# A change to a kernel

A Trainium2 kernel in Tile. Each change is traced through the code before it is run; then its result is given, and at the end why.

## The inputs

The reference program's inputs, by name, type and shape:

~~~text
x: float32 [16, 100, 256]
ctx_1024: float32 [16, 361, 256]
mask_Bx1x1xS2_ff1: float32 [16, 1, 1, 361]
L0_xattn_wq: float32 [256, 256]
L0_xattn_bq: float32 [256]
L0_xattn_wk: float32 [256, 256]
L0_xattn_bk: float32 [256]
L0_xattn_wv: float32 [256, 256]
L0_xattn_bv: float32 [256]
L0_xattn_wo: float32 [256, 256]
L0_xattn_bo: float32 [256]
L0_ffn_norm_g: float32 [256]
L0_ffn_norm_b: float32 [256]
L0_ffn_slot_g: float32 [256]
L0_ffn_slot_b: float32 [256]
L0_ffn_scale: float32 [1]
L0_ffn_slot_embeds: float32 [16, 64, 256]
L0_ffn_Wg: float32 [16, 256, 512]
L0_ffn_bg: float32 [16, 512]
L0_ffn_Wu: float32 [16, 256, 512]
L0_ffn_bu: float32 [16, 512]
L0_ffn_Wd: float32 [16, 512, 256]
L0_ffn_bd: float32 [16, 256]
~~~

## The kernel

This version passes the check below. Parts that the changes do not touch are left out, as marked.

~~~python
from collections import deque
from contextlib import ExitStack
import concourse.bass as bass
import concourse.tile as tile
from concourse import mybir
from concourse._compat import with_exitstack
from concourse.masks import make_identity
F32 = mybir.dt.float32
AF = mybir.ActivationFunctionType
ALU = mybir.AluOpType
AX = mybir.AxisListType
PSUM = bass.MemoryType.PSUM
DRAM = bass.MemoryType.DRAM
B, N, D = 16, 100, 256
H, HD = 16, 16
S2 = 361
KC = 120
E, S, F = 16, 64, 512
ES = E * S
P = 128
KD = D // P
FC = F // P
GROUPS = (2, 2, 4, 4, 4)
QE = 4
NQ = E // QE
EPS = 1e-5
NEVER = float("inf")
SLACK = 0.6
MASK_DMA = 5.0
COLD = 7.0
HOP = 0.12
class Clock:
    def __init__(self, banks):
        self.t = {"PE": 0.0, "DVE": 0.0, "ACT": 0.0, "POOL": 0.0}
        self.table = None
        self.banks = deque([0.0] * banks)
    def run(self, engine, dur, *after):
        start = max(self.t[engine], *after, 0.0)
        if engine == "PE" and start < COLD:
            dur *= 2.0
        self.t[engine] = start + dur
        return start + dur + HOP
    def pe(self, cols, *after):
        return self.run("PE", cols * 0.00167, *after)
    def psum_dve(self, cols, *after):
        return self.run("DVE", 0.13 + cols * 0.0011, *after)
    def copy(self, cols, *after):
        return self.run("ACT", 0.14 + cols * 0.00088, *after)
    def act(self, table, cols, *after):
        dur = 0.15 + cols * 0.00096
        if table != self.table:
            self.table = table
            dur += 1.28
        return self.run("ACT", dur, *after)
    def bank(self):
        return self.banks.popleft()
    def free(self, t):
        self.banks.append(t)
    def bank_ready(self, n):
        return max(list(self.banks)[:n], default=0.0)
class Task:
    def __init__(self, gen, clock, at_once=1):
        self.gen, self.clock, self.done = gen, clock, False
        self.kind, self.at_once = gen.__name__, at_once
        self.step()
    def step(self):
        try:
            self.when, self.banks, *rest = next(self.gen)
            self.needs = rest[0] if rest else (0.5, 0.5, 0.5)
        except StopIteration:
            self.done = True
    def ready(self):
        t = self.when() if callable(self.when) else self.when
        return max(t, self.clock.bank_ready(self.banks))
@with_exitstack
def xattn_ffn_kernel(
# ... lines 77 to 81 left out
    wq: bass.AP,
    bq: bass.AP,
    wk: bass.AP,
    bk: bass.AP,
    wv: bass.AP,
    bv: bass.AP,
    wo: bass.AP,
    bo: bass.AP,
# ... lines 90 to 102 left out
):
    nc = tc.nc
    ctx.enter_context(tc.manual_schedule())
    ck = Clock(4)
    const = ctx.enter_context(tc.tile_pool(name="const", bufs=1))
    dram = ctx.enter_context(tc.tile_pool(name="dram", bufs=1, space=DRAM))
    two = ctx.enter_context(tc.tile_pool(name="two", bufs=2))
    ps_at = ctx.enter_context(tc.tile_pool(name="ps_at", bufs=1, space=PSUM))
    at_all = ps_at.tile([P, 4, 512], F32, name="at")
    ps_mm = ctx.enter_context(tc.tile_pool(name="ps_mm", bufs=4, space=PSUM))
    def mm_tile(name):
        return ps_mm.tile([P, 512], F32, tag="mm", name=name)
    starts = [sum(GROUPS[:g]) for g in range(len(GROUPS))]
    NG = max(GROUPS)
    accs, x_t = {}, {}
    def load_x(g):
        accs[g] = two.tile([N, NG, D], F32, tag="acc", name="acc", bufs=3)
        step = 2 if g else 1
        for i in range(0, GROUPS[g], step):
            b = starts[g] + i
            nc.sync.dma_start(
                accs[g][:, i : i + step, :], x[b : b + step].rearrange("b n d -> n b d")
            )
            if b == 0:
                load_kv(0)
        x_t[g] = ck.t["PE"] + 7.0 if g else 3.9
    loads, kv_t = {}, {}
    def load_kv(b):
        c_sb = two.tile([P, 3, D], F32, tag="c_sb", name="c_sb")
        nc.sync.dma_start(c_sb[:KC, 0:2, :], kv[b, : 2 * KC].rearrange("(c p) d -> p c d", p=KC))
        nc.sync.dma_start(c_sb[: S2 - 2 * KC, 2, :], kv[b, 2 * KC :])
        loads[b] = c_sb
        kv_t[b] = ck.t["PE"] + 6.0 if b else 5.4
    w_sb = {}
    def load_w(name, w, queue=nc.scalar):
        w_sb[name] = const.tile([P, KD, D], F32, name=name)
        queue.dma_start(w_sb[name], w.rearrange("(k p) o -> p k o", p=P))
    ident = const.tile([P, P], F32, name="ident")
    make_identity(nc, ident)
    neghalf = const.tile([P, 8], F32, name="neghalf")
    nc.gpsimd.memset(neghalf, -0.5)
    RING = 5 * QE * NG * P
    ring = const.tile([P, RING], F32, name="ring")
    se = ring[:, : ES // P * D].rearrange("p (c d) -> p c d", d=D)
    mrow = ring[:B, ES // P * D : ES // P * D + S2]
    mrow_d = dram.tile([B, S2], F32, name="mrow_d")
    NPAR = 8 + E * FC
    at = ES // P * D + S2 + 3
    par1 = ring[:NPAR, at : at + P]
    par2 = ring[: E * FC, at + P : at + 2 * P]
    pattern = ring[:, at + 2 * P : at + 3 * P]
    assert at + 3 * P <= QE * NQ * GROUPS[0] * P
    mask0 = two.tile([P, 4, 3 * N], F32, tag="aT", name="mask0")
    mask0 = mask0.rearrange("p r n -> p (r n)")[:, :S2]
    nc.vector.memset(mask0, 0.0)
    MAXROW, MASKROW = (16, 0), (17, 1)
    load_x(0)
    nc.scalar.dma_start(mrow, mask.rearrange("b i j k -> (b i j) k"))
    nc.scalar.dma_start(
        mask0.rearrange("(r c) s -> r c s", c=32)[:, MASKROW[0], :],
        mask[0].rearrange("i j k -> (i j) k").to_broadcast([4, S2]),
    )
    load_w("wk", wk)
    para = const.tile([4, P], F32, name="para")
    for i, v in enumerate((bq, bk)):
        nc.scalar.dma_start(para[2 * i : 2 * i + 2, :], v.rearrange("(a p) -> a p", p=P))
    nc.scalar.activation(two.tile([P, 8], F32, tag="rstd", name="warm"), neghalf, AF.Exp)
    load_w("wq", wq, nc.sync)
    load_w("wv", wv, nc.sync)
    bcs = {}
    def load_bc(name, v):
        bcs[name] = const.tile([P, D], F32, name=name + "_bc")
        nc.gpsimd.dma_start(bcs[name], v.partition_broadcast(P))
    load_bc("bv", bv)
    sc_bc = const.tile([P, 1], F32, name="sc_bc")
    def late_parameters():
        for i, v in enumerate((slot_g, slot_b, norm_g, norm_b)):
            nc.gpsimd.dma_start(par1[2 * i : 2 * i + 2, :], v.rearrange("(a p) -> a p", p=P))
        nc.gpsimd.dma_start(par1[8:NPAR, :], bg.rearrange("e (a p) -> (e a) p", p=P))
        nc.gpsimd.dma_start(par2, bu.rearrange("e (a p) -> (e a) p", p=P))
        nc.gpsimd.dma_start(sc_bc, scale.partition_broadcast(P))
    idv = ident.rearrange("p (j c) -> p j c", c=32)
    sel = const.tile([P, 2], F32, name="sel")
    e_max = const.tile([P, 2], F32, name="e_max")
    e_mask = const.tile([P, 2], F32, name="e_mask")
    for par in range(2):
        nc.vector.tensor_reduce(
            sel[:, par : par + 1], idv[:, :, 16 * par : 16 * par + 16], AX.XY, ALU.add
        )
        for t, row in ((e_max, MAXROW[par]), (e_mask, MASKROW[par])):
            nc.vector.tensor_reduce(t[:, par : par + 1], idv[:, :, row : row + 1], AX.XY, ALU.add)
    hm = const.tile([P, 2], F32, name="hm")
    nc.vector.tensor_scalar_mul(hm, sel, HD**-0.5)
    mxps = []
    for par in range(2):
        mp = const.tile([N, P], F32, name=f"mxp{par}")
        nc.vector.memset(mp, 0.0)
        mxps.append(mp)
    def value_pads(vp, engine=nc.vector):
        vp = vp.rearrange("p (c x k w) -> p c x k w", c=3, k=4, w=HD)
        for c in range(3):
            engine.memset(vp[:, c, :, 1:3, :], 0.0)
            engine.memset(vp[:, c, :, 1:3, 0:1], 1.0)
        return vp
    vpads = []
    def pads_work():
        for i in range(2):
            vpads.append(
                value_pads(const.tile([P, 3 * H * 32], F32, name=f"vpad{i}"), nc.gpsimd)
            )
            ck.run("POOL", 2.6)
            if i == 0:
                late_parameters()
                ck.run("POOL", 3.6)
    early_kT, early_vpads = [], []
    def early_work():
        at = QE * NQ * GROUPS[0] * P
        for i in range(2):
            yield 17.0, 0, (0.0, 0.0, 0.0)
            early_vpads.append(value_pads(ring[:, at : at + 3 * H * 32], nc.gpsimd))
            ck.run("POOL", 3.0)
            at += 3 * H * 32
            n = KD * 2 * S2
            early_kT.append(ring[:, at : at + n].rearrange("p (k t s) -> p k t s", k=KD, t=2))
            at += n
        assert at <= RING
    wo_sb = const.tile([P, KD, D], F32, name="wo_sb")
    bo_bc = const.tile([P, D], F32, name="bo_bc")
    ones = const.tile([P, P], F32, name="ones")
    nc.vector.memset(ones, 1.0)
    def late_loads():
        nc.vector.tensor_scalar(mrow, mrow, -1.0, 1e9, ALU.add, ALU.mult)
        ck.run("DVE", 0.35)
        nc.sync.dma_start(mrow_d, mrow)
        load_kv(1)
        nc.sync.dma_start(wo_sb, wo.rearrange("(k p) o -> p k o", p=P))
        nc.sync.dma_start(bo_bc, bo.partition_broadcast(P))
    parT = const.tile([P, NPAR + E * FC], F32, name="parT")
    ba = const.tile([P, 4], F32, name="ba")
    sgb = const.tile([P, 4], F32, name="sgb")
    bq_c = [ba[:, i : i + 1] for i in (0, 1)]
    bk_c = [ba[:, i : i + 1] for i in (2, 3)]
    sg_c = [sgb[:, i : i + 1] for i in (0, 1)]
    sb_c = [sgb[:, i : i + 1] for i in (2, 3)]
    ng_c = [parT[:, i : i + 1] for i in (4, 5)]
    nb_c = [parT[:, i : i + 1] for i in (6, 7)]
    def col(base, e, fc):
        i = base + e * FC + fc
        return parT[:, i : i + 1]
    qb = const.tile([P, KD, 2], F32, name="qb")
    kb = const.tile([P, KD, 2], F32, name="kb")
    kb2 = const.tile([P, 1], F32, name="kb2")
    par_t = [NEVER]
    z_done = set()
    def bias_work():
        yield (lambda: 6.0 if z_done else NEVER), 1
        pt = mm_tile("ba_t")
        nc.tensor.transpose(pt[:, :4], para, ident[:4, :4])
        nc.vector.tensor_copy(ba, pt[:, :4])
        t = ck.run("DVE", 0.2, ck.run("PE", 0.2, 4.4, ck.bank()))
        ck.free(t)
        for t, b_c, m, e in ((kb, bk_c, sel, e_max), (qb, bq_c, hm, e_mask)):
            for oc in range(KD):
                for par in range(2):
                    nc.vector.scalar_tensor_tensor(
                        out=t[:, oc, par : par + 1],
                        in0=b_c[oc],
                        scalar=m[:, par : par + 1],
                        in1=e[:, par : par + 1],
                        op0=ALU.mult,
                        op1=ALU.add,
                    )
                    par_t[0] = ck.run("DVE", 0.13)
            if t is kb:
                nc.vector.scalar_tensor_tensor(
                    out=kb2,
                    in0=e_mask[:, 0:1],
                    scalar=-1e9,
                    in1=kb[:, 0, 0:1],
                    op0=ALU.mult,
                    op1=ALU.add,
                )
                nc.vector.tensor_scalar(mask0, mask0, 1e9, kb2, ALU.mult, ALU.add)
                ck.run("DVE", 0.5)
    bo_t = [NEVER]
    def parameter_work():
        yield 14.0, 0, (0.0, 0.0, 0.0)
        nc.gpsimd.dma_start(
            se, slot_embeds.rearrange("e s d -> (e s) d").rearrange("(c p) d -> p c d", p=P)
        )
        yield 22.0, 1, (0.4, 0.15, 0.3)
        pt = mm_tile("par_t")
        nc.tensor.transpose(pt[:, :NPAR], par1, ident[:NPAR, :NPAR])
        nc.tensor.transpose(pt[:, NPAR : NPAR + E * FC], par2, ident[: E * FC, : E * FC])
        nc.scalar.copy(parT, pt[:, : NPAR + E * FC])
        t = ck.copy(132, ck.run("PE", 0.4, 22.0, ck.bank()))
        ck.free(t)
        nc.vector.tensor_scalar_mul(sgb, parT[:, :4], sc_bc)
        ck.run("DVE", 0.15, t)
    def bo_work():
        yield 14.0, 0, (0.0, 0.4, 0.0)
        nc.vector.tensor_reduce(pattern[:, 0:1], idv[:, :, 0:32:HD], AX.XY, ALU.add)
        nc.vector.tensor_copy(pattern[:, 1:], pattern[:, 0:1].to_broadcast([P, P - 1]))
        ck.run("DVE", 0.35)
        yield (lambda: 16.0 if 1 in values_t else NEVER), 1, (1.0, 0.45, 0.0)
        ps = mm_tile("bo_ps")
        for oc in range(KD):
            nc.tensor.matmul(
                ps[:, :D], lhsT=pattern, rhs=wo_sb[:, oc, :], start=oc == 0, stop=oc == KD - 1
            )
        nc.vector.tensor_tensor(bo_bc, bo_bc, ps[:, :D], ALU.subtract)
        t = ck.psum_dve(256, ck.pe(512, ck.bank()))
        ck.free(t)
        bo_t[0] = t
    seT = const.tile([P, KD, ES], F32, name="seT")
    def stats(src, n, mv):
        st = two.tile([P, 6], F32, tag="st", name="st")
        nc.vector.bn_stats(st[:n], src)
        nc.vector.bn_aggr(mv, st[:n])
        return 0.6
    def rstd(var, n, w, twice=False):
        r = two.tile([P, 8], F32, tag="rstd", name="rstd")
        if twice:
            nc.vector.tensor_scalar(r[:n, :w], var, 1.0 + EPS, EPS * EPS, ALU.mult, ALU.add)
        else:
            nc.vector.tensor_scalar_add(r[:n, :w], var, EPS)
        nc.gpsimd.tensor_tensor(r[:n, :w], r[:n, :w], neghalf[:n, :w], ALU.pow)
        return r
    def slot_work():
        mv = const.tile([P, ES // P, 2], F32, name="mv")
        t = 0.0
        for c in range(ES // P):
            yield 24.0, 0, (0.0, 0.6, 0.0)
            t = ck.run("DVE", stats(se[:, c, :], P, mv[:, c, :]))
        r = rstd(mv[:, :, 1], P, ES // P)
        nc.vector.scalar_tensor_tensor(
            out=mv[:, :, 0], in0=mv[:, :, 0], scalar=-1.0, in1=r, op0=ALU.mult, op1=ALU.mult
        )
        t = ck.run("DVE", 0.2, ck.run("POOL", 0.7, ck.run("DVE", 0.15)))
        ts = []
        for c in range(ES // P):
            yield t, 0, (0.0, 0.0, 0.5)
            nc.scalar.activation(
# ... lines 346 to 348 left out
        for g in range(2):
            for kd in range(KD):
                yield ts[4 * g + 3], 1, (0.5, 0.0, 0.7)
                ps = mm_tile("se_t")
                for c in range(4):
                    nc.tensor.transpose(
                        ps[:, c * P : (c + 1) * P],
                        se[:, g * 4 + c, kd * P : (kd + 1) * P],
                        ident,
                    )
                dst = seT[:, kd, g * 512 : (g + 1) * 512]
                nc.scalar.activation(dst, ps, AF.Identity, bias=sb_c[kd], scale=sg_c[kd])
                t = ck.copy(512, ck.run("PE", 0.45, ck.bank(), ts[4 * g + 3]))
                ck.free(t)
            seT_t[g] = t
    seT_t = [NEVER, NEVER]
    with_bo = {}
    qps, keys, values_t, values_of, cxs_of, out_t = {}, {}, {}, {}, {}, {}
    def query_work(b, n=2):
# ... lines 368 to 370 left out
        mv4 = two.tile([N, 2, 2], F32, tag="mv4", name="mv4")
        for i in range(n):
            ck.run("DVE", stats(accs[g][:, i0 + i, :], N, mv4[:, i, :]), x_t[g])
        r4 = rstd(mv4[:, :n, 1], N, n)
        t = ck.run("POOL", 0.7, ck.run("DVE", 0.15))
        yield t, 0, (0.0, 0.45 * n, 0.0)
        z4 = const.tile([N, 2, D], F32, tag="z4", name="z4")
        for i in range(n):
            nc.vector.tensor_scalar(
# ... lines 380 to 383 left out
                ALU.subtract,
                ALU.mult,
            )
            t = ck.run("DVE", 0.35, t)
        z_done.add(b)
        yield t, 1, (0.2 * n, 0.0, 0.25 * n)
        xT = const.tile([P, KD, 2 * N], F32, tag="xT", name="xT")
        ps = mm_tile("x_t")
        for kd in range(KD):
            for i in range(n):
                nc.tensor.transpose(
                    ps[:, (n * kd + i) * N : (n * kd + i + 1) * N],
                    z4[:, i, kd * P : (kd + 1) * P],
                    ident[:N, :N],
                )
        nc.scalar.copy(
            xT[:, :, : n * N], ps[:, : KD * n * N].rearrange("p (k n) -> p k n", k=KD)
        )
        t = ck.copy(200 * n, ck.run("PE", 0.2 * n, t, ck.bank()))
        ck.free(t)
        yield t, 1, (0.7 * n, 0.5 * n, 0.5 * n)
        if b % 2 == 0:
            qp = two.tile([P, KD, 2, 2 * N], F32, tag="qp", name="qp")
# ... lines 407 to 409 left out
        ps = mm_tile("q_ps")
        for oc in range(KD):
            for kd in range(KD):
                nc.tensor.matmul(
                    ps[:, oc * n * N : (oc + 1) * n * N],
                    lhsT=w_sb["wq"][:, kd, oc * P : (oc + 1) * P],
# ... lines 416 to 418 left out
                )
        t = max(ck.pe(400 * n, t, ck.bank()), par_t[0] if par_t[0] < NEVER else 10.5)
        for oc in range(KD):
            src = ps[:, oc * n * N : (oc + 1) * n * N]
            nc.vector.tensor_scalar(
                qp[:, oc, 0, cols], src, hm[:, 0:1], qb[:, oc, 0:1], ALU.mult, ALU.add
            )
            nc.scalar.activation(
                qp[:, oc, 1, cols], src, AF.Identity, bias=qb[:, oc, 1:2], scale=hm[:, 1:2]
            )
            first = ck.psum_dve(100 * n, t)
            t = ck.copy(100 * n, first)
            if b == oc == 0:
                qps[b] = (qp, first)
        ck.free(t)
        for i in range(n):
            qps.setdefault(b + i, (qp, t))
        yield (lambda: bo_t[0]), 0, (0.0, 0.0, 0.0)
        a = accs[g][:, i0 : i0 + n, :]
        nc.gpsimd.tensor_tensor(a, a, bo_bc[:N].unsqueeze(1).to_broadcast([N, n, D]), ALU.add)
        t = ck.run("POOL", 0.55 * n)
        for i in range(n):
            with_bo[b + i] = t
    def key_work(b):
        yield (lambda: 0.0 if b in loads else NEVER), 0, (0.0, 0.0, 0.0)
        if b + 1 < B and b + 1 not in loads:
            load_kv(b + 1)
        c_sb = loads[b]
        cT = const.tile([P, KD, S2], F32, tag="cT", name="cT")
        ts = []
        for kd in range(KD):
            yield kv_t[b], 1, (0.4, 0.0, 0.5)
            ps = mm_tile("c_t")
            for c in range(3):
                n = KC if c < 2 else S2 - 2 * KC
                nc.tensor.transpose(
                    ps[:, c * KC : c * KC + n],
                    c_sb[:n, c, kd * P : (kd + 1) * P],
                    ident[:n, :n],
                )
            nc.scalar.copy(cT[:, kd, :], ps[:, :S2])
            ts.append(ck.copy(361, ck.run("PE", 0.33, ck.bank(), kv_t[b])))
            ck.free(ts[-1])
        t = max(ts)
        early = group_of[b] == 1
        kT = early_kT[b % 2] if early else None
        for oc in range(KD):
            yield (
                lambda: t if kT is not None or keys_fit(b) else NEVER
            ), 1, (1.3, 0.65, 0.65)
            if kT is None:
                live.add(b)
                kT = two.tile([P, KD, 2, S2], F32, tag="kT", name="kT")
            ps = mm_tile("k_ps")
            for kd in range(KD):
                nc.tensor.matmul(
                    ps[:, :S2],
                    lhsT=w_sb["wk"][:, kd, oc * P : (oc + 1) * P],
# ... lines 477 to 479 left out
                )
            tk = max(ck.pe(722, t, ck.bank()), par_t[0] if par_t[0] < NEVER else 10.2)
            for par in range(2):
                one = slice(par, par + 1)
                if b == oc == par == 0:
                    nc.vector.scalar_tensor_tensor(
# ... lines 486 to 488 left out
                        in1=mask0,
                        op0=ALU.mult,
                        op1=ALU.add,
                    )
                    tk = ck.psum_dve(361, tk)
                elif par == 0 if group_of[b] < 2 else oc == 0:
                    nc.vector.tensor_scalar(
                        kT[:, oc, par, :], ps[:, :S2], sel[:, one], kb[:, oc, one], ALU.mult, ALU.add
                    )
                    tk = ck.psum_dve(361, tk)
                else:
                    nc.scalar.activation(
# ... lines 501 to 505 left out
                    )
                    tk = ck.copy(361, tk)
            ck.free(tk)
            for par in range(2):
                first = b == oc == par == 0
                keys[b, 2 * oc + par] = (kT, tk if first else tk + MASK_DMA)
                if first:
                    continue
                nc.sync.dma_start(
                    kT.rearrange("(r c) k t s -> r c k t s", c=32)[:, MASKROW[par], oc, par, :],
                    mrow_d[b : b + 1].to_broadcast([4, S2]),
                )
        vp = values_of[b] = (early_vpads if early else vpads)[b % 2]
        for c in range(3):
            yield (lambda: t if b or 0 in qps else NEVER), 1, (0.9, 0.45, 0.0)
            ps = mm_tile("v_ps")
            for kd in range(KD):
                nc.tensor.matmul(
                    ps[: KC + 1, :D],
                    lhsT=cT[:, kd, c * KC : c * KC + KC + 1],
                    rhs=w_sb["wv"][:, kd, :],
                    start=kd == 0,
                    stop=kd == KD - 1,
                )
            nc.vector.tensor_tensor(
                vp[: KC + 1, c, :, 0:4:3, :],
                ps[: KC + 1, :D].rearrange("p (x k w) -> p x k w", k=2, w=HD),
                bcs["bv"][: KC + 1, :].rearrange("p (x k w) -> p x k w", k=2, w=HD),
                ALU.add,
            )
            tv = ck.psum_dve(256, ck.pe(512, t, ck.bank()))
            ck.free(tv)
        values_t[b] = tv
    def later_keys(b):
        yield from key_work(b)
    def later_queries(b):
        yield from query_work(b)
    xns, xnTs = {}, {}
    def out_work(b):
        g = group_of[b]
        comb = None
        for cb in range(4):
            yield (lambda: cx_t.get((b, cb), NEVER)), 0, (0.0, 1.1, 0.0)
            cxs = cxs_of[b]
            oc, par = divmod(cb, 2)
            mine, comb = cxs[:, par, oc], cxs[:, 0]
            rs = const.tile([P, N], F32, tag="rs", name="rs", bufs=2)
            nc.vector.stream_shuffle(rs, mine, [MAXROW[par]] * 32)
            nc.vector.reciprocal(rs, rs)
            t = ck.run("DVE", 1.05, cx_t[b, cb])
            soon = b == GROUPS[0] - 1 and cb == 3
            (nc.vector if soon else nc.gpsimd).tensor_tensor(mine, mine, rs, ALU.mult)
            t = ck.run("DVE", 0.25) if soon else ck.run("POOL", 0.45, t)
            if par:
                yield t, 0, (0.0, 0.25, 0.0)
                nc.vector.tensor_tensor(comb[:, oc], comb[:, oc], mine, ALU.add)
                t = ck.run("DVE", 0.25, t)
        yield (lambda: max(t, with_bo.get(b, NEVER))), 1, (0.9, 0.45, 0.0)
        ps = mm_tile("o_ps")
        for oc in range(KD):
            nc.tensor.matmul(
                ps[:N, :D],
                lhsT=comb[:, oc, :],
                rhs=wo_sb[:, oc, :],
                start=oc == 0,
                stop=oc == KD - 1,
            )
        x1 = accs[g][:, b - starts[g], :]
        nc.vector.tensor_tensor(x1, ps[:N, :D], x1, ALU.add)
        t = ck.psum_dve(256, ck.pe(512, t, ck.bank()))
        ck.free(t)
        live_cxs.remove(b)
        yield t, 0, (0.0, 0.8, 0.0)
        z = xns[g][:, b - starts[g], :]
        mv1 = two.tile([N, 2], F32, tag="mv1", name="mv1")
        t = ck.run("DVE", stats(x1, N, mv1), t)
        r1 = rstd(mv1[:, 1:2], N, 1, twice=True)
        t = ck.run("POOL", 0.65, ck.run("DVE", 0.15, t))
        yield (lambda: t if not g or not left[g - 1] else NEVER), 0, (0.0, 0.4, 0.0)
        nc.vector.tensor_scalar(z, x1, mv1[:, 0:1], r1[:N, 0:1], ALU.subtract, ALU.mult)
        t = ck.run("DVE", 0.35, t)
        yield t, 1, (0.3, 0.0, 0.35)
        ps = mm_tile("xn_t")
        for kd in range(KD):
            nc.tensor.transpose(
                ps[:, kd * N : (kd + 1) * N], z[:, kd * P : (kd + 1) * P], ident[:N, :N]
            )
        i = b - starts[g]
        t = ck.run("PE", 0.2, t, ck.bank())
        for kd in range(KD):
            nc.scalar.activation(
# ... lines 597 to 601 left out
            )
            t = ck.copy(100, t)
        ck.free(t)
        out_t[b] = t
    class Unit:
        def __init__(self, b, cb):
            self.b, self.cb = b, cb
            self.oc, self.par = divmod(cb, 2)
            self.at = at_all
            qp, self.q_t = qps[b]
            self.q = qp[:, self.oc, self.par, b % 2 * N : (b % 2 + 1) * N]
            kT, self.k_t = keys[b, cb]
            self.k = kT[:, self.oc, self.par, :]
        def maxima(self):
            for r in range(4):
                rows = slice(32 * r, 32 * r + 32)
                nc.tensor.matmul(
                    self.at[:N, r, :S2], lhsT=self.q[rows], rhs=self.k[rows], start=True, stop=True
                )
            m = MAXROW[self.par]
            mxv = mxps[self.par].rearrange("p (j c) -> p j c", c=32)
            nc.vector.tensor_reduce(
                mxv[:, :, m : m + 1], self.at[:N, :, :S2], AX.X, ALU.max, negate=True
            )
            self.t = ck.run("DVE", 1.66, ck.run("PE", 0.87, self.q_t, self.k_t, free_t[0]))
            phase[0] = "max"
        def queries(self):
            tp = self.at[:, 0, 512 - N :]
            nc.tensor.transpose(tp, mxps[self.par], ident[:N, :N])
            self.q2 = two.tile([P, N], F32, tag="q2", name="q2")
            nc.vector.tensor_tensor(self.q2, tp, self.q, ALU.add)
            self.t = ck.run("DVE", 0.26, ck.run("PE", 0.15, self.t))
            phase[0] = "queries"
        def exponentials(self):
            for c in range(3):
                for r in range(4):
                    rows = slice(32 * r, 32 * r + 32)
                    nc.tensor.matmul(
                        self.at[: KC + 1, r, c * N : (c + 1) * N],
                        lhsT=self.k[rows, c * KC : c * KC + KC + 1],
                        rhs=self.q2[rows],
                        start=True,
                        stop=True,
                    )
            self.aT = two.tile([P, 4, 3 * N], F32, tag="aT", name="aT")
            nc.scalar.activation(self.aT[: KC + 1], self.at[: KC + 1, :, : 3 * N], AF.Exp)
            self.t = free_t[0] = ck.act("exp", 1080, ck.run("PE", 0.85, self.t))
            phase[0] = "exp"
            if self.cb == 3:
                live.discard(self.b)
        def values(self):
            if self.cb == 0:
                live_cxs.add(self.b)
                cxs_of[self.b] = two.tile([P, 2, KD, N], F32, tag="cxs", name="cxs")
                fill.append(Task(out_work(self.b), ck, 2))
            cx = mm_tile("cx")
            for c in range(3):
                n = KC if c < 2 else S2 - 2 * KC
                for r in range(4):
                    nc.tensor.matmul(
                        cx[32 * r : 32 * r + 32, :N],
                        lhsT=values_of[self.b][
# ... lines 664 to 678 left out
    live, live_cxs = set(), set()
    def keys_fit(b):
        return len(live) < 2
    def values_ready(u):
        if u.b not in values_t or (u.cb == 0 and len(live_cxs) == 2):
            return NEVER
        return max(u.t, values_t[u.b])
    def units(g):
        last = None
        def finish(u):
            u.values()
            if (u.b, u.cb) == (0, 3):
                for _ in range(NW):
                    load_weights()
            if u.cb == 3 and u.b + 1 in group and u.b + 2 in group:
                fill.append(Task(key_work(u.b + 2), ck))
# ... lines 695 to 717 left out
    at = 0
# ... lines 719 to 727 left out
    def slots_of(g, q):
        n = GROUPS[g]
        return regions[g, q].rearrange("p (e k b s) -> p e k b s", e=QE, k=KD, b=n)
    def eouts_of(g, q):
        return regions[g, q].rearrange("p (e b d) -> p e b d", e=QE // 2, d=D)
    tops, logits, sums, slot_t = {}, {}, {}, {}
    combined = [0] * len(GROUPS)
    def dispatch_quarter(g, p, q):
        b0 = 2 * p
        def gate():
            if any(starts[g] + b0 + i not in out_t for i in range(2)):
                return NEVER
            if (g and combined[g - 1] < NQ - 1) or not lg_free:
                return NEVER
            return max(seT_t[q // 2], out_t[starts[g] + b0 + 1])
# ... lines 743 to 755 left out
        slot = lg_free.pop(0)
        lgs = lg_all[:, slot]
        mx = two.tile([P, 4], F32, tag="mx", name="d_mx")
        ex = two.tile([P, 4, N], F32, tag="ex", name="d_ex")
        sm = two.tile([P, 4], F32, tag="sm", name="d_sm")
        def copies(t):
            nc.scalar.copy(lgs, lgv)
            return ck.copy(400, t)
        def maxima(src, t):
            nc.vector.tensor_reduce(mx, src, AX.X, ALU.max, negate=True)
            return ck.run("DVE", 0.6, t)
        def exponentials(src, t):
            for i in range(4):
                nc.scalar.activation(
                    ex[:, i],
                    src[:, i],
                    AF.Exp,
                    bias=mx[:, i : i + 1],
                    accum_out=sm[:, i : i + 1],
                )
                t = ck.act("exp", 130, t)
            return t
# ... lines 778 to 794 left out
        def dispatch():
            disp = two.tile([N, 2, 256], F32, tag="disp", name="disp")
# ... lines 797 to 835 left out
        if (g, p) not in tops:
            tops[g, p] = [two.tile([P, 2, N], F32, tag="top", name="top"), 0, 0.0]
# ... lines 838 to 847 left out
    def combine_weights(g, p):
# ... lines 849 to 853 left out
        nm = two.tile([N, 2], F32, tag="c_mx", name="c_mx")
# ... lines 855 to 859 left out
        dg = const.tile([P, 2, N], F32, tag="dg", name="dg")
# ... lines 861 to 864 left out
        ps = mm_tile("neg_top")
# ... lines 866 to 888 left out
        sm = const.tile([N, 2], F32, tag=f"c_sm{p}", name="c_sm", bufs=2)
        ps = mm_tile("c_sums")
# ... lines 891 to 898 left out
    def exponentials(g, p, q, total, t):
        w = lg_all[:, logits[g, p, q]]
        nc.scalar.activation(w, w, AF.Exp)
        t = ck.act("exp", 400, t)
        if q:
            nc.gpsimd.tensor_tensor(total, total, w[:, 0:2], ALU.add)
            nc.gpsimd.tensor_tensor(total, total, w[:, 2:4], ALU.add)
            t = ck.run("POOL", 1.2, t)
        else:
            nc.gpsimd.tensor_tensor(total, w[:, 0:2], w[:, 2:4], ALU.add)
            t = ck.run("POOL", 0.6, t)
        return t
    NCOMB = max(
        n // 2 * NQ + (GROUPS[g - 1] // 2 if g else 0) for g, n in enumerate(GROUPS)
    )
    lg_all = const.tile([P, NCOMB, 4, N], F32, name="lg_all")
# ... lines 915 to 953 left out
    NW = 6
    w_all = const.tile([P, NW, KD * F], F32, name="w_all")
    w_free = list(range(NW))
    weights, slot_of, biases = {}, {}, {}
    NK = E * len(GROUPS)
# ... lines 959 to 965 left out
    def load_weights():
# ... lines 967 to 970 left out
        slot = slot_of[k, name] = w_free.pop(0)
        src = {"wg": Wg, "wu": Wu, "wd": Wd}[name][e]
# ... lines 973 to 975 left out
        if name == "wd":
            if k % 2 == 0:
                biases[k // 2] = two.tile([P, D], F32, tag="bd", name="bd_bc")
            rows = slice(S * (k % 2), S * (k % 2) + S)
            nc.sync.dma_start(biases[k // 2][rows], bd[e].partition_broadcast(S))
    def give_back(*names):
        for n in names:
            w_free.append(slot_of[n])
            load_weights()
    def down(g, e, hts):
# ... lines 986 to 988 left out
        FB = 512 // (n * S)
        for half in range(n // 2):
# ... lines 991 to 1005 left out
            nc.vector.tensor_tensor(
                eouts_of(g, q)[:, j // 2, 2 * half : 2 * half + 2, :],
                dn.rearrange("p (b d) -> p b d", d=D),
                biases[k // 2].unsqueeze(1).to_broadcast([P, 2, D]),
                ALU.add,
            )
            t = ck.psum_dve(512, ck.pe(2048, ck.bank()))
            ck.free(t)
            done_t[g, q] = t
        give_back((k, "wd"), (k + 1, "wd"))
    def experts(g):
        n = GROUPS[g]
        T = n * S
        FB = 512 // T
        pair = []
        for e in range(E):
            k = g * E + e
            q, j = divmod(e, QE)
            hts = []
            for part in range(FC // FB):
                hT = const.tile([P, 512], F32, tag="hT", name="hT", bufs=5)
                ge = two.tile([P, 512], F32, tag="ge", name="ge")
                fcs = range(part * FB, (part + 1) * FB)
                for kind in range(2):
                    yield (lambda: NEVER if slots_left[g, q] else slot_t[g, q]), 1
                    load_weights()
                    w = weights[k, ("wg", "wu")[kind]]
                    ps = mm_tile(("gp", "up")[kind])
                    for f, fc in enumerate(fcs):
                        for kd in range(KD):
                            nc.tensor.matmul(
                                ps[:, f * T : (f + 1) * T],
                                lhsT=w[:, kd, fc * P : (fc + 1) * P],
# ... lines 1039 to 1041 left out
                            )
                    t = ck.pe(1024, slot_t[g, q], ck.bank())
                    for f, fc in enumerate(fcs):
                        cols = slice(f * T, (f + 1) * T)
                        if kind == 0:
# ... lines 1047 to 1050 left out
                        else:
                            nc.vector.scalar_tensor_tensor(
# ... lines 1053 to 1055 left out
                                in1=ge[:, cols],
                                op0=ALU.add,
                                op1=ALU.mult,
                            )
                            t = ck.psum_dve(T, t, tg)
                    ck.free(t)
                hts.append((hT, t))
                if part == 0:
                    if e % 2 == 0 and pair:
                        yield from down(g, e - 2, pair)
                        pair = []
                    if e % QE == 1 and e > 1:
                        yield from combine_quarter(g, q - 1)
            give_back((k, "wg"), (k, "wu"))
            pair.append(hts)
        yield from down(g, E - 2, pair)
        yield from combine_quarter(g, NQ - 1)
    def all_experts():
        for g in range(len(GROUPS)):
            yield from experts(g)
    streams = {"units": None, "experts": Task(all_experts(), ck)}
    dispatches = []
    WINDOW = 4
    begun = False
    ck.t["PE"] = 1.4
    def warm_up():
        nc.tensor.matmul(at_all[:, 3, 384:], lhsT=ident, rhs=ident, start=True, stop=True)
        ck.pe(P)
    group = 0
    ck.t["DVE"], ck.t["ACT"], ck.t["POOL"] = 2.6, 4.6, 3.0
    ck.table = "exp"
    fill.append(Task(query_work(0, 1), ck, 2))
# ... lines 1088 to 1093 left out
    while streams["experts"]:
        g = len(accs)
        if g <= min(group, len(GROUPS) - 1) and group and (g < 3 or combined[g - 3] == NQ):
            load_x(g)
        if group < len(GROUPS) and not streams["units"]:
            if group in accs:
# ... lines 1100 to 1104 left out
                elif group == 0:
                    fill.append(Task(key_work(1), ck))
                    fill.append(Task(parameter_work(), ck))
                    fill.append(Task(bo_work(), ck))
                    fill.append(Task(early_work(), ck))
                    fill.append(Task(slot_work(), ck))
                    load_x(1)
                    fill.append(Task(later_queries(2), ck))
                    fill.append(Task(later_keys(2), ck))
                    fill.append(Task(later_keys(3), ck))
                xns[group] = const.tile([N, NG, D], F32, tag="xn", name="xn")
                xnTs[group] = const.tile([P, KD, NG * N], F32, tag="xnT", name="xnT")
                streams["units"] = Task(units(group), ck)
                group += 1
        side = fill
        units_first = [streams["units"]] if streams["units"] and (begun or group == 1) else []
        waiting = streams["experts"].ready() == NEVER
        if waiting:
            units_first = dispatches[:WINDOW] + units_first
            side = sorted(fill, key=lambda t: t.kind != "out_work")
            if group == 1 and 0 in qps:
                kinds = (
                    "early_work",
                    "bo_work",
                    "query_work",
                    "out_work",
                    "slot_work",
                    "key_work",
                    "parameter_work",
                )
                side = sorted(
                    fill,
                    key=lambda t: kinds.index(t.kind) if t.kind in kinds else len(kinds),
                )
        else:
            units_first = units_first + dispatches[:WINDOW]
        tasks = []
        for t in units_first + side[: WINDOW if begun else 2 * WINDOW]:
            if sum(u.kind == t.kind for u in tasks) < t.at_once:
                tasks.append(t)
        tasks.append(streams["experts"])
        now = ck.t["PE"] + 0.05
        ready = [t.ready() for t in tasks]
        if not begun:
            first_units = streams["units"] if group == 1 else None
            for i, t in enumerate(tasks):
                if t is first_units:
                    lead = [i]
                    break
            else:
                lead = [
                    i
                    for i, t in enumerate(tasks)
                    if t.kind in ("out_work", "all_experts") or t in dispatches[:1]
                ] if group > 1 else []
            soonest = min((ready[i] for i in lead), default=NEVER)
            by_keys = any(t.kind in ("key_work", "later_keys") and r <= now for t, r in zip(tasks, ready))
            for i, t in enumerate(tasks):
                if i in lead or soonest == NEVER:
                    continue
                pe, dve, act = t.needs
                end = max(now, ready[i]) + pe if pe else ready[i]
                vector = max(ck.t["DVE"], end) + dve if dve else 0.0
                scalar = max(ck.t["ACT"], end) + act if act else 0.0
                late = 0.15 + SLACK * pe
                if not first_units:
                    fits = max(end, vector, scalar) <= soonest + late
                elif phase[0] == "max":
                    fits = max(end, vector) <= soonest + late and scalar <= soonest + late + 1.2
                elif phase[0] != "queries":
                    fits = (
                        end <= soonest + late
                        and vector <= soonest + late + 0.8
                        and scalar <= soonest + late + 3.3
                        and (pe or not by_keys or vector <= now + 1.3)
                    )
                else:
                    fits = not any(t.needs)
                if not fits:
                    ready[i] = max(ready[i], soonest + 0.01)
            if ready[-1] <= now:
                ready[:-1] = [NEVER] * (len(ready) - 1)
        first = next((i for i, r in enumerate(ready) if r <= now), None)
        if first is None:
            first = min(range(len(ready)), key=lambda i: ready[i])
            assert ready[first] < NEVER
            if not begun and now + 0.2 < ready[first] and phase[0] != "queries":
                warm_up()
                continue
# ... lines 1194 to 1196 left out
        if task.done:
            fill[:] = [t for t in fill if t is not task]
            dispatches[:] = [t for t in dispatches if t is not task]
            for name, t in streams.items():
                if t is task:
                    streams[name] = None
                    if name == "units":
                        g = group - 1
                        for p in range(GROUPS[g] // 2):
                            for q in range(NQ):
                                dispatches.append(Task(dispatch_quarter(g, p, q), ck, 2))
                            dispatches.append(Task(combine_weights(g, p), ck))
_INS = [
# ... lines 1210 to 1233 left out
_OUTS = [((16, 100, 256), "float32")]
def kernel(**inputs):
# ... lines 1236 to 1242 left out
    for name in _INS:
        a = _np.ascontiguousarray(inputs[name])
        arrays[f"in_{name}_dram"] = a
        args.append(nc.dram_tensor(f"in_{name}_dram", a.shape, _mybir.dt.from_np(a.dtype), kind="ExternalInput").ap())
    for i, (shape, dtype) in enumerate(_OUTS):
        dt = _mybir.dt.from_np(_np.dtype(dtype))
        args.append(nc.dram_tensor(f"out_{i}_dram", shape, dt, kind="ExternalOutput").ap())
# ... lines 1250 to 1255 left out
~~~

## The check

Each version is built for the chip and then run in the instruction-level simulator with its race detector on. The run must end, and the outputs must be finite and agree with the reference within bounds. A version can fail by a data race, a semaphore race, a deadlock, NaN or inf, wrong values, a read of memory that it has not written, or a refusal by the build. The simulator fills memory that was never written with NaN and refuses most reads of bytes that still belong to an earlier tile. Tile gives a tile its slot at its first write; tiles of one tag take their slots in the order in which the code first writes them, while other ready work may be reordered; a deadlock over slots is found when the kernel is built. The race detector takes semaphore waits and drains, with what follows from them, as order. Queue order serves between TensorE's matmuls and transposes, except in the row-tile case below; on another engine it does not order a compute instruction's write after an earlier compute instruction's read, whatever the distance. It also counts as data races, when nothing orders them, two engines on one PSUM bank and 32-partition quadrant, reads included; two matmuls from different row tiles of one tiling mode into one bank and quadrant; and two Pool instructions in which different Q7 cores both read or both write the same 16 partitions, the cores being counted from each operand's start partition. A wait on an engine's compute instruction covers its earlier compute instructions. Most reads of SBUF or PSUM bytes last written under another tensor's name are refused, padding included.

## Change 1, to the kernel above

~~~diff
--- before.py
+++ after.py
@@ -150,8 +150,8 @@
     at = ES // P * D + S2 + 3
     par1 = ring[:NPAR, at : at + P]
     par2 = ring[: E * FC, at + P : at + 2 * P]
-    pattern = ring[:, at + 2 * P : at + 3 * P]
-    assert at + 3 * P <= QE * NQ * GROUPS[0] * P
+    pattern = ring[:, at + 2 * P : at + 4 * P].rearrange("p (k m) -> p k m", k=KD)
+    assert at + 4 * P <= QE * NQ * GROUPS[0] * P
     mask0 = two.tile([P, 4, 3 * N], F32, tag="aT", name="mask0")
     mask0 = mask0.rearrange("p r n -> p (r n)")[:, :S2]
     nc.vector.memset(mask0, 0.0)
@@ -163,17 +163,12 @@
         mask[0].rearrange("i j k -> (i j) k").to_broadcast([4, S2]),
     )
     load_w("wk", wk)
-    para = const.tile([4, P], F32, name="para")
-    for i, v in enumerate((bq, bk)):
+    para = const.tile([6, P], F32, name="para")
+    for i, v in enumerate((bq, bk, bv)):
         nc.scalar.dma_start(para[2 * i : 2 * i + 2, :], v.rearrange("(a p) -> a p", p=P))
-    nc.scalar.activation(two.tile([P, 8], F32, tag="rstd", name="warm"), neghalf, AF.Exp)
+    nc.scalar.activation(two.tile([P, 8], F32, tag="rstd", name="warm", bufs=6), neghalf, AF.Exp)
     load_w("wq", wq, nc.sync)
     load_w("wv", wv, nc.sync)
-    bcs = {}
-    def load_bc(name, v):
-        bcs[name] = const.tile([P, D], F32, name=name + "_bc")
-        nc.gpsimd.dma_start(bcs[name], v.partition_broadcast(P))
-    load_bc("bv", bv)
     sc_bc = const.tile([P, 1], F32, name="sc_bc")
     def late_parameters():
         for i, v in enumerate((slot_g, slot_b, norm_g, norm_b)):
@@ -238,7 +233,7 @@
         nc.sync.dma_start(wo_sb, wo.rearrange("(k p) o -> p k o", p=P))
         nc.sync.dma_start(bo_bc, bo.partition_broadcast(P))
     parT = const.tile([P, NPAR + E * FC], F32, name="parT")
-    ba = const.tile([P, 4], F32, name="ba")
+    ba = const.tile([P, 6], F32, name="ba")
     sgb = const.tile([P, 4], F32, name="sgb")
     bq_c = [ba[:, i : i + 1] for i in (0, 1)]
     bk_c = [ba[:, i : i + 1] for i in (2, 3)]
@@ -257,8 +252,8 @@
     def bias_work():
         yield (lambda: 6.0 if z_done else NEVER), 1
         pt = mm_tile("ba_t")
-        nc.tensor.transpose(pt[:, :4], para, ident[:4, :4])
-        nc.vector.tensor_copy(ba, pt[:, :4])
+        nc.tensor.transpose(pt[:, :6], para, ident[:6, :6])
+        nc.vector.tensor_copy(ba, pt[:, :6])
         t = ck.run("DVE", 0.2, ck.run("PE", 0.2, 4.4, ck.bank()))
         ck.free(t)
         for t, b_c, m, e in ((kb, bk_c, sel, e_max), (qb, bq_c, hm, e_mask)):
@@ -301,14 +296,16 @@
         ck.run("DVE", 0.15, t)
     def bo_work():
         yield 14.0, 0, (0.0, 0.4, 0.0)
-        nc.vector.tensor_reduce(pattern[:, 0:1], idv[:, :, 0:32:HD], AX.XY, ALU.add)
-        nc.vector.tensor_copy(pattern[:, 1:], pattern[:, 0:1].to_broadcast([P, P - 1]))
-        ck.run("DVE", 0.35)
+        pat = two.tile([P, 8], F32, tag="rstd", name="pat", bufs=6)
+        nc.vector.tensor_reduce(pat[:, 0:1], idv[:, :, 0:32:HD], AX.XY, ALU.add)
+        nc.vector.tensor_scalar(pat[:, 1:3], ba[:, 4:6], -1.0, pat[:, 0:1], ALU.mult, ALU.add)
+        nc.vector.tensor_copy(pattern, pat[:, 1:3].unsqueeze(2).to_broadcast([P, KD, P]))
+        ck.run("DVE", 0.7)
         yield (lambda: 16.0 if 1 in values_t else NEVER), 1, (1.0, 0.45, 0.0)
         ps = mm_tile("bo_ps")
         for oc in range(KD):
             nc.tensor.matmul(
-                ps[:, :D], lhsT=pattern, rhs=wo_sb[:, oc, :], start=oc == 0, stop=oc == KD - 1
+                ps[:, :D], lhsT=pattern[:, oc], rhs=wo_sb[:, oc, :], start=oc == 0, stop=oc == KD - 1
             )
         nc.vector.tensor_tensor(bo_bc, bo_bc, ps[:, :D], ALU.subtract)
         t = ck.psum_dve(256, ck.pe(512, ck.bank()))
@@ -321,7 +318,7 @@
         nc.vector.bn_aggr(mv, st[:n])
         return 0.6
     def rstd(var, n, w, twice=False):
-        r = two.tile([P, 8], F32, tag="rstd", name="rstd")
+        r = two.tile([P, 8], F32, tag="rstd", name="rstd", bufs=6)
         if twice:
             nc.vector.tensor_scalar(r[:n, :w], var, 1.0 + EPS, EPS * EPS, ALU.mult, ALU.add)
         else:
@@ -439,8 +436,10 @@
         t = ck.run("POOL", 0.55 * n)
         for i in range(n):
             with_bo[b + i] = t
+    making = []
     def key_work(b):
-        yield (lambda: 0.0 if b in loads else NEVER), 0, (0.0, 0.0, 0.0)
+        yield (lambda: 0.0 if b in loads and not making else NEVER), 0, (0.0, 0.0, 0.0)
+        making.append(b)
         if b + 1 < B and b + 1 not in loads:
             load_kv(b + 1)
         c_sb = loads[b]
@@ -527,14 +526,17 @@
                     start=kd == 0,
                     stop=kd == KD - 1,
                 )
-            nc.vector.tensor_tensor(
-                vp[: KC + 1, c, :, 0:4:3, :],
-                ps[: KC + 1, :D].rearrange("p (x k w) -> p x k w", k=2, w=HD),
-                bcs["bv"][: KC + 1, :].rearrange("p (x k w) -> p x k w", k=2, w=HD),
-                ALU.add,
-            )
-            tv = ck.psum_dve(256, ck.pe(512, t, ck.bank()))
+            dst = vp[: KC + 1, c, :, 0:4:3, :]
+            src = ps[: KC + 1, :D].rearrange("p (x k w) -> p x k w", k=2, w=HD)
+            tv = ck.pe(512, t, ck.bank())
+            if ck.t["DVE"] <= ck.t["ACT"]:
+                nc.vector.tensor_copy(dst, src)
+                tv = ck.psum_dve(256, tv)
+            else:
+                nc.scalar.copy(dst, src)
+                tv = ck.copy(256, tv)
             ck.free(tv)
+        making.clear()
         values_t[b] = tv
     def later_keys(b):
         yield from key_work(b)
@@ -1127,10 +1129,10 @@
                     "early_work",
                     "bo_work",
                     "query_work",
+                    "parameter_work",
+                    "slot_work",
                     "out_work",
-                    "slot_work",
                     "key_work",
-                    "parameter_work",
                 )
                 side = sorted(
                     fill,
~~~

### Trace

1. The hunks, in order.
- `pattern` widens from 128 to 256 columns of `ring`, viewed as [P, 2, 128]; the assert moves to `at + 4 * P`.
- `para` grows to [6, 128] and also loads `bv`; `warm` gets `bufs=6`; `bcs` and its Pool DMA go.
- `ba` grows to [P, 6].
- `bias_work` transposes six rows into `pt[:, :6]` (tag "mm").
- `bo_work` builds `pat` (tag "rstd") from `ba[:, 4:6]` and broadcasts it into `pattern`; `lhsT` becomes `pattern[:, oc]`.
- `rstd` tiles get `bufs=6`.
- The list `making` gates the start of `key_work`.
- The value evacuation becomes a copy from `v_ps` to `vp`, on VectorE or ScalarE.
- `kinds` is reordered.

2. Does `pattern` fit? `at` = 8·256 + 361 + 3 = 2412. `pattern` covers columns 2668 to 2923, and `at + 4 * P` = 2924. The bound is 4·4·2·128 = 4096, where `early_work` starts its pads. The assert holds and the early tiles are not touched.

3. Is `para` legal and filled? Three DMAs write rows 0-1, 2-3 and 4-5, each from a 256-vector viewed as [2, 128]. The transpose reads `para` with `ident[:6, :6]` and writes [128, 6] in fp32 to PSUM. The copy fills all six columns of `ba`, so `ba[p, 4 + oc]` = `bv[oc·128 + p]`. The removed block takes one Pool DMA and the waits of the value add on it; the only printed reader of `bcs` was that add. The SBUF change is 1024 bytes per partition freed against a few small slots added.

4. Does the arithmetic agree? The attention weights of a head sum to one after `mine * rs`, so adding `bv` to every value adds `bv` to the normalised context. The column of ones gives the sum row, which lands as a 1 on the first row of the other parity's 16 rows. That is rows 0 and 16 of every 32, which `idv[:, :, 0:32:HD]` selects into `pat[:, 0:1]`. The new scalar op gives `pat[:, 1 + oc]` = −`bv` chunk + pattern. The matmul contracts over partitions: `ps` = Σ (pattern − bv)·wo over `oc` = 0 (`start`) and 1 (`stop`). Then `bo_bc − ps` = bo − pattern·wo + bv·wo. The ordering of `bv` as `oc·128 + p` matches `wo_sb`, loaded as "(k p) o -> p k o". The sign and layout are right. The row 120 overlap of chunks 0 and 1 is copied with the same `KC + 1` extent, and `values` reads n = 120, 120, 121 rows.

5. Is `ba` written before `bo_work` reads it in code order? `bias_work` is ready at 6.0 once `z_done` is non-empty, which the first `query_work` brings about. `bo_work` first yields 14.0. The line that appends `bias_work` is left out (1088 to 1093). The passing code reads `qb`, derived from `ba`, in the first query evacuation, which every unit needs, and the clock values there are 10.2 and 10.5. The first task step at 14.0 follows those unless nothing else is ready, and key and query tasks are ready earlier. The write precedes the read.

6. Are the new VectorE operands legal? `tensor_scalar` takes an immediate and a [P, 1] fp32 pointer, all starting at partition 0. `pat[:, 0:3]` is written before it is read, and columns 3 to 7 are never read. The three ops are chained by read-after-write on `pat`, which Tile guards with semaphores. The copy has a zero step on its source only. `pat` is written and fully read inside one task step, so its slot frees at once. All three printed allocations of tag "rstd" carry `bufs=6`.

7. Can `making` block the build? `key_work(0)` appends 0 and clears after chunk 2. The tasks `key_work(1)`, `later_keys(2)` and `later_keys(3)` wait on it. The holder can stall only on `keys_fit` or, for b = 0, on `0 in qps`, which `query_work(0, 1)` meets without keys. For b = 1, `live` holds at most {0}. Batches 2 and 3 use `early_kT` and skip `keys_fit`. Batch 1 is loaded by `key_work(0)` or `late_loads`, batch 2 only once `key_work(1)` has started, batch 3 once `later_keys(2)` has started, so the order 1, 2, 3 is forced. For b ≥ 4, `key_work(u.b + 2)` is appended after `values` of (b, 3), when `live.discard(b)` has run. With one task per kind admitted, a blocked `key_work` could hide the holder only if it stood earlier in `fill`; tasks are appended in rising b. The lines that start the first keys of later groups are left out (695 to 717, 1100 to 1104).

8. Does the gate harm the slots? `cT` has one slot and `c_sb` two. With `making`, `cT` of b + 1 is first written after the last `v_ps` matmul of b in code order, so its slot is free. `load_kv(b + 1)` is issued at the start of b, when `c_sb` of b − 1 has been read. Both tags are safer than before.

9. Are `early_kT` and `early_vpads` filled when batches 2 and 3 index them? `early_work` is ready at 17.0, needs nothing and stays first in `kinds`. `later_keys(2)` now starts only after `key_work(1)` has finished its values, later than before, and `later_keys` ranks last. The lists are filled by then.

10. Does the ScalarE copy race? Each `v_ps` tile has one reader, so no second engine reads its bank while the copy runs. The destination `vp[:121, c, :, 0:4:3, :]` has three free dims [8, 2, 16] at partition 0, fp32, read from PSUM. The Trainium skill page "SBUF — State Buffer" states that an operand is a start address with step and count pairs in a 4-D layout, partitions coming from dim 0, which this shape meets. The pads (k = 1, 2) come from Pool memsets and are disjoint. Earlier matmul reads of the same `vp` by batch b − 2 are write-after-read edges on a tile that Tile tracks across engines. Code order puts `values` of (b − 2, 3) before the task in the printed `finish`.

11. Does the new `kinds` order break data order in `ring`? `parameter_work` and `slot_work` rise above `out_work`. The `se` DMA step is ready at 14.0 with no needs and now ranks above `slot_work`, ready at 24.0. `sgb` is written at the 22.0 step, which also outranks the `se_t` steps that read `sg_c`. `late_parameters` must precede the 22.0 step; the caller of `pads_work` is left out, and the values of batch 0 already need `vpads`. `bo_work` reads `pattern` before `bo_t` is set; every `out_work` waits on `with_bo`, and dispatch, which writes the `ring` regions, waits on `out_t`.

12. Weighing. No fault follows from the printed lines. The remaining risks are a build-time block or slot deadlock from the altered task order, in lines left out, and a read of `ba` ahead of its write. The riskiest new access is `ba[:, 4:6]` in `bo_work`, closed by `yield 14.0` against the 6.0 readiness of `bias_work`. The forecast is a pass.

Verdict before the run: it passes the check (chance of passing: 73 in 100).

### Result

The version passed the check.

## Why change 1 passed

A near version deadlocked:

~~~text
DeadlockException: Deadlock detected!
Tile cT_402 (needed by I-407, InstTensorCopy from kernel.py::456) is waiting for a slot of tag 'cT' (without tag= or offset=, a tile's tag is its name) of pool 'const' (bufs=1); all of that tag's slots are held by cT_289.
If the tiles on a line above must be live at the same time, raise bufs= for their tag or give some of them another tag.
  line 1249, in kernel: with _tile.TileContext(nc) as tc:
~~~

From that version to this one:

~~~diff
--- before.py
+++ after.py
@@ -437,6 +437,8 @@
         for i in range(n):
             with_bo[b + i] = t
+    making = []
     def key_work(b):
-        yield (lambda: 0.0 if b in loads else NEVER), 0, (0.0, 0.0, 0.0)
+        yield (lambda: 0.0 if b in loads and not making else NEVER), 0, (0.0, 0.0, 0.0)
+        making.append(b)
         if b + 1 < B and b + 1 not in loads:
             load_kv(b + 1)
@@ -535,4 +537,5 @@
                 tv = ck.copy(256, tv)
             ck.free(tv)
+        making.clear()
         values_t[b] = tv
     def later_keys(b):
~~~

The weakest place is the tag "cT": `cT = const.tile([P, KD, S2], F32, tag="cT", name="cT")`, in a pool with `bufs=1`. A `key_work` task holds that slot from its first `nc.scalar.copy(cT[:, kd, :], ps[:, :S2])` until its last `v_ps` matmul, across 6 yields (1 + 2 + 3), since the first `c_t` yield comes before that copy.

The deciding rule comes from the message: tiles of one tag cannot be live together beyond `bufs`. In the near version `cT_402` waits at its first copy while `cT_289` holds the only slot. Likely a second key task was traced before the first had issued its remaining matmuls; the message does not name the batches. `key_work` and `later_keys` are different kinds, so the one-task-per-kind filter admits both.

`b in loads and not making`, with `making.append(b)` at the start and `making.clear()` after the third value chunk, makes key tasks run one after another. Every read of one `cT` is then traced before the next `cT` is written.

The same single-slot tile stands in the original kernel without a gate. There, likely only the order produced by the `Clock` estimates and `kinds` kept two key tasks apart, and this change alters both. The pass is a build and simulator result; the chip was not run.

The trace in hindsight. The forecast was right. Step 8 decided it: the next `cT` is first written after the last `v_ps` matmul of the previous batch. Its words "safer than before" understate the point, since the near version, without the gate, deadlocks.

Two details are false, without effect on the verdict. In step 10, batches 2 and 3 use `early_vpads`, so the `vp` of batches 4 and 5 was last read by batches 0 and 1, not by batch b − 2. In step 5, the value 10.2 stands in the key evacuation; only 10.5 is in the query evacuation.

Steps 5, 7 and 11 rested on left-out lines (the append of `bias_work`, the start of later groups' keys, the caller of `pads_work`). Step 9 was a timing guess that `early_work` fills its lists first. The pass settles these for this build: no block on `making`, no slot deadlock, no early read of `ba`. Step 12 ranked the `ba[:, 4:6]` read as riskiest, whereas the near version's failure lay at `cT`.

To carry over. When a change alters the time estimates or priorities of a hand-written task scheduler, list each `bufs=1` tile that stays live across a yield. Under `tc.manual_schedule()`, check that an explicit gate, not timing, stops a second task from first-writing that tag before the first task's last read is traced, or raise `bufs=` for the tag.
